# A change to a kernel

A Trainium2 kernel in raw Bass. Each change is traced through the code before it is run; then its result is given, and at the end why.

## The kernel

This version passes the check below. Parts that the changes do not touch are left out, as marked.

~~~python
from contextlib import ExitStack
import concourse.bass as bass
import numpy as np
from concourse import mybir
B = 1024
NF = 39
D = 32
K1 = 128
HALF = K1 // 2
HH = HALF // 2
K2 = 128
DC = 16
T1, T2 = 512, 256
P = 128
TILES = B // P
QUARTERS = 4
GT = 512
GB = GT // D
ACC = 256
QUAD = P // D
COPIES = P // NF
KX = COPIES * NF
HM = (NF + 1) // 2
IN_HALF = (HM, NF - HM)
GI = NF
GR = HALF + GI
GQ = 32
STEPS = P // QUAD
STEP = STEPS // QUARTERS
BLOCKS = [(0, 12, 0, 0, 0), (12, 24, 0, GQ, 0), (24, 36, 0, 2 * GQ, 0), (36, NF, 0, 3 * GQ, 0),
          (GQ, NF, GQ, 3 * GQ, NF - 36)]
GSLOTS = 12
NARR = 5
NPROD = 7
FIRST = 4
TURN_BEHIND = 2
ALU = mybir.AluOpType
ACT = mybir.ActivationFunctionType
AXIS = mybir.AxisListType
F32 = mybir.dt.float32
I32 = mybir.dt.int32
ARRAYS_OF = [(0, 1), (1, 2), (0, 2), (1, 3), (0, 3), (2, 3), (0, 4)]
LAST_USE = [max(k for k, of in enumerate(ARRAYS_OF) if a in of) for a in range(NARR)]
BASE_SETS = [(0, 1, 3, 10), (0, 4, 15, 20), (0, 6, 14, 27)]
LEFT_STEP = 17
HEAD = 2
EACH = 8
TURN_AT = (6, 11, 13)
WARM_UP = 6
GOES = 3
PART = NF // GOES
RING = 5
CUT = 2
def lookup_pairs(table_rows):
    fits = [f for f, rows in enumerate(table_rows) if rows % EACH == 0 and rows // EACH <= P]
    out = []
    for c in range(GOES):
        own = [f for f in fits if f // PART == c]
        out += [(own[i], own[i + 1]) for i in range(0, len(own) - 1, 2)]
    return out
def pieces():
    out = [(a, c * NF, base[a], NF) for a in range(1, 4) for c, base in enumerate(BASE_SETS)]
    return out + [(4, 0, LEFT_STEP, NF), (4, NF, 0, NF)]
def plan_products():
    fields = [[r % NF for r in range(KX)]] + [[None] * KX for _ in range(1, NARR)]
    for a, row, field, rows in pieces():
        fields[a][row:row + rows] = [(field + r) % NF for r in range(rows)]
    pair = [[(i, j) for i, j in zip(fields[a], fields[b]) if j is not None] for a, b in ARRAYS_OF]
    assert len({(min(p), max(p)) for rows in pair for p in rows}) == sum(map(len, pair)) == NF * (NF + 1) // 2
    return pair
ROWS_OF = [len(rows) for rows in plan_products()]
def constants():
    part = {"ident": np.eye(P, dtype=np.float32)}
    part["near"] = -(np.arange(P, dtype=np.float32)[:, None] + (EACH - 1) / (2 * EACH))
    part["row"] = np.tile(np.arange(EACH, dtype=np.float32), (P, 1))
    return part
def columns_of(part):
    at, out = 0, {}
    for name, a in part.items():
        out[name] = (at, at + a.shape[1])
        at += a.shape[1]
    return out, at
def build(nc, ap, out):
    cols, ncols = columns_of(constants())
    table_rows = [ap[f"tbl_{f}"].shape[0] for f in range(NF)]
    pairs = lookup_pairs(table_rows)
    lookups = [f for pair in pairs for f in pair]
    npairs = len(pairs)
    jobs = [(t, i) for t in range(HEAD) for i in range(npairs)]
    head_cuts = (0, 2, 5, npairs, npairs + (npairs + 1) // 2, len(jobs))
    table_cuts = list(range(0, npairs, 2)) + [npairs]
    with ExitStack() as ctx:
        def sb(name, shape, dt=F32):
            return ctx.enter_context(nc.sbuf_tensor(name, shape, dt))
        def bank(name):
            return ctx.enter_context(nc.psum_tensor(name, [P, 512], F32))
        def sem(name):
            return ctx.enter_context(nc.semaphore(name))
# ... lines 99 to 102 left out
        w_top1_z2 = sb("w_top1_z2", [P, T1])
        w_top1_z1 = sb("w_top1_z1", [HALF + DC, T1])
        w_top2 = sb("w_top2", [P, T1 // P, T2])
        w_top3 = sb("w_top3", [P, T2 // P])
        b_top1 = sb("b_top1", [P, T1 // P])
        b_top2 = sb("b_top2", [P, T2 // P])
        ids = sb("ids", [P, TILES, NF], I32)
        x = sb("x", [P, RING, PART, D])
        tok = sb("tok", [P, 2, STEPS, HALF + KX])
        x_apart = sb("x_apart", [P, 2, STEP, QUAD * GI])
        xt = sb("xt", [KX, 2, 2 * GT])
        arrays = sb("arrays", [KX, 2, NARR - 1, 2 * GT])
        prod = sb("prod", [P, 2, NPROD, 2 * GT])
        m_sum = sb("m_sum", [P, HM, P])
        g_sum = sb("g_sum", [P, GSLOTS, P])
        z2 = sb("z2", [P, P])
        z1_odd = sb("z1_odd", [HALF, P])
        small = sb("small", [P, 2, P])
        z1_dense = small[0:HALF + DC, :, :]
        y = small[3 * D:3 * D + 1, :, :]
        h1 = sb("h1", [P, T1 // P, P])
        h2 = sb("h2", [P, T2 // P, P])
        def rooms(of):
            taken = [0]
            def room(columns):
                taken[0] += columns
                assert taken[0] <= of.shape[-1]
                return of[:, taken[0] - columns:taken[0]]
            return room
        early = rooms(prod[:, 0, :, :].rearrange("p k n -> p (k n)"))
        late = rooms(prod[:, 1, :, :].rearrange("p k n -> p (k n)"))
        sums = rooms(m_sum[:, 0:HM - 1, :].rearrange("p m n -> p (m n)"))
        tables = late(len(lookups) * EACH * D).rearrange("p (f n) -> p f n", n=EACH * D)
        head_ids = [early(npairs * 2 * P), late(npairs * 2 * P)]
        one_hot = [sums(2 * P) for _ in range(2)]
        picked = [sums(2 * EACH * D) for _ in range(2)]
        row_of = late(HEAD * NF).bitcast(I32)
        row_mask = late(HEAD * NF * EACH).rearrange("p (t f c) -> p t f c", t=HEAD, c=EACH)
        w_pair_turned = early(NPROD * HALF).rearrange("p (k n) -> p k n", n=HALF)
        w_final1_turned = early(GSLOTS * HALF).rearrange("p (k n) -> p k n", n=HALF)
        def ids_of(lo, hi):
            t = lo // npairs
            return head_ids[t][:, (lo - t * npairs) * 2 * P:(hi - t * npairs) * 2 * P]
        acc = bank("acc")
        fresh = [bank("fresh0"), bank("fresh1")]
        misc = bank("misc")
        gram = ctx.enter_context(nc.psum_tensor("gram", [P, 4, 512], F32))
        last_z1 = gram[:, 0, :]
        last_h1 = [fresh[0][:, 0:P], fresh[1][:, 0:P], acc[:, 0:P], gram[:, 1, 0:P]]
        last_h2 = [misc[:, 0:P], gram[:, 2, 0:P]]
        def cf(name):
            return const[:, cols[name][0]:cols[name][1]]
        s_ids = sem("s_ids")
        s_head_ids = [sem(f"s_head_ids{i}") for i in range(len(head_cuts) - 1)]
        s_const = sem("s_const")
        s_table = [sem(f"s_table{i}") for i in range(len(table_cuts) - 1)]
        s_wpair = sem("s_wpair")
        s_wfinal1 = sem("s_wfinal1")
# ... lines 161 to 163 left out
        head_gathered = [sem(f"head_gathered{c}") for c in range(HEAD * GOES)]
        gathered = [sem(f"gathered{s}") for s in range(RING)]
# ... lines 166 to 169 left out
        rows_found = sem("rows_found")
        masks_ready = sem("masks_ready")
        one_hot_ready = sem("one_hot_ready")
        lookup_done = sem("lookup_done")
        picked_ready = sem("picked_ready")
        looked_up = sem("looked_up")
        fields_turned = sem("fields_turned")
        fields_copied = sem("fields_copied")
        apart_ready = sem("apart_ready")
        xtr_done = sem("xtr_done")
        xt_ready = sem("xt_ready")
        array_ready = [None] + [[sem(f"array_ready{a}_{s}") for s in range(2)] for a in range(1, NARR)]
        prod_ready = [sem(f"prod_ready{k}") for k in range(NPROD)]
        main_done = sem("main_done")
        hidden_turned = sem("hidden_turned")
        gram_done = [sem("gram_done_a"), sem("gram_done_b")]
        sums_kept = sem("sums_kept")
        last_kept = sem("last_kept")
# ... lines 188 to 201 left out
        y_ready = sem("y_ready")
        y_out = [sem("y_out0"), sem("y_out1")]
        block = ctx.enter_context(nc.Block())
        end = QUARTERS * TILES
        def jobs_up_to(t, c):
            return len([i for tile, i in jobs if tile < t or (tile == t and pairs[i][0] // PART <= c)])
        @block.sync
        def _(sp):
            sp.dma_start(ids[:, :, :], ap["ids"].rearrange("(t p) f -> p t f", p=P)).then_inc(s_ids, 16)
            def load_head_ids(i):
                lo, hi = head_cuts[i:i + 2]
                sp.dma_start(ids_of(lo, hi).bitcast(I32), ap["head_ids"][lo * 2 * P:hi * 2 * P].partition_broadcast(P))\
                  .then_inc(s_head_ids[i], 16)
            def load_tables(i):
                lo, hi = table_cuts[i:i + 2]
                sp.dma_start(tables[:, 2 * lo:2 * hi, :], ap["head_tables"][:, 2 * lo:2 * hi, :]).then_inc(s_table[i], 16)
            sp.dma_start(const[:, :], ap["const"]).then_inc(s_const, 16)
            for i in range(len(table_cuts) - 1):
                load_head_ids(i)
                load_tables(i)
            for i in range(len(table_cuts) - 1, len(head_cuts) - 1):
                load_head_ids(i)
            sp.dma_start(w_pair[:, :, :], ap["w_pair"]).then_inc(s_wpair, 16)
            sp.dma_start(w_pair_turned, ap["w_pair_turned"]).then_inc(s_wpair, 16)
            sp.dma_start(w_final1[:, :, :], ap["w_final1"]).then_inc(s_wfinal1, 16)
            sp.dma_start(w_final1_turned, ap["w_final1_turned"]).then_inc(s_wfinal1, 16)
            sp.dma_start(w_layer2[:, :, :], ap["w_layer2"]).then_inc(s_wlayer2, 16)
            sp.dma_start(w_top1_z1[0:HALF, :], ap["W_top1"][0:HALF, :]).then_inc(s_wtop, 16)
            sp.dma_start(w_top1_z2[:, :], ap["W_top1"][HALF:HALF + K2, :]).then_inc(s_wtop, 16)
            sp.dma_start(w_top1_z1[HALF:, :], ap["W_top1"][HALF + K2:, :]).then_inc(s_wtop, 16)
            sp.dma_start(w_top2[:, :, :], ap["W_top2"].rearrange("(k p) n -> p k n", p=P)).then_inc(s_wtop, 16)
            sp.dma_start(w_top3[:, :], ap["W_top3"]).then_inc(s_wtop, 16)
            sp.dma_start(b_top1[:, :], ap["b_top1"]).then_inc(s_wtop, 16)
            sp.dma_start(b_top2[:, :], ap["b_top2"]).then_inc(s_wtop, 16)
            def build_arrays(quarter):
                sp.wait_ge(xt_ready, 2 * (quarter + 1))
                for a, row, field, rows in pieces()[::2 if quarter < 2 else 1]:
                    if quarter >= 2:
                        sp.wait_ge(prod_ready[LAST_USE[a]], 2 * (quarter - 1))
                    sp.dma_start(arrays[row:row + rows, quarter % 2, a - 1, :], xt[field:field + rows, quarter % 2, :])\
                      .then_inc(array_ready[a][quarter % 2], 16)
            for quarter in range(end):
                build_arrays(quarter)
            sp.wait_ge(y_out[0], 16 * TILES // 2)
            sp.wait_ge(y_out[1], 16 * TILES // 2)
        @block.gpsimd
        def _(pool):
            pool.wait_ge(s_ids, 16)
            for t in range(TILES):
                for c in range(GOES):
                    part = GOES * t + c
                    if part >= RING:
                        pool.wait_ge(fields_turned, part - RING + 1)
                    for i in range(PART):
                        f = c * PART + i
                        if t < HEAD and f in lookups:
                            continue
                        pool.indirect_dma_start(
                            out=x[:, part % RING, i, :], out_offset=None, in_=ap[f"tbl_{f}"],
                            in_offset=bass.IndirectOffsetOnAxis(ap=ids[:, t, f:f + 1], axis=0),
                        ).then_inc(head_gathered[part] if t < HEAD else gathered[part % RING], 16)
        @block.tensor
        def _(pe):
            def look_up(at):
# ... lines 266 to 269 left out
                for k in range(2):
                    rows = table_rows[pairs[i][k]] // EACH
                    if at >= 2 and k == 0:
                        pe.wait_ge(picked_ready, at - 1)
                    last = nc.tensor.matmul(gram[:, at % 2, k * EACH * D:(k + 1) * EACH * D],
                                            one_hot[at % 2][0:rows, k * P:(k + 1) * P], tables[0:rows, 2 * i + k, :],
                                            start=True, stop=True)
                last.then_inc(lookup_done, 1)
            def transposes(quarter):
                t, q = divmod(quarter, QUARTERS)
                pe.wait_ge(fields_copied, 2 * (t + 1))
                for g in range(2):
                    if quarter >= 1:
                        pe.wait_ge(xt_ready, 2 * (quarter - 1) + g + 1)
                    for u in range(QUAD):
                        last = nc.tensor.transpose(fresh[g][0:KX, u * P:(u + 1) * P],
                                                   tok[:, t % 2, q * STEP + g * QUAD + u, HALF:], cf("ident"))
                    last.then_inc(xtr_done, 1)
            def hidden(quarter, k):
                if k == 0 and quarter >= 1:
                    pe.wait_ge(hidden_turned, quarter)
                rows = ROWS_OF[k]
                pe.wait_ge(prod_ready[k], 2 * quarter + 2)
                by_s = prod[0:rows, quarter % 2, k, :].rearrange("p (r s d) -> p s r d", s=QUAD, d=D)
                for half in range(2):
# ... lines 295 to 300 left out
            def gram_sums(quarter, g):
                t, q = divmod(quarter, QUARTERS)
                pe.wait_ge(hidden_turned, quarter + 1)
                pe.wait_ge(apart_ready, quarter + 1)
                if quarter == 0:
                    pe.wait_ge(picked_ready, len(jobs))
                else:
                    pe.wait_ge(sums_kept, quarter)
                for u in range(QUAD):
                    last = nc.tensor.matmul(gram[0:GR, 2 * g + u // 2, (u % 2) * QUAD * GI:(u % 2 + 1) * QUAD * GI],
                                            tok[:, t % 2, q * STEP + g * QUAD + u, 0:GR],
                                            x_apart[:, quarter % 2, g * QUAD + u, :], start=True, stop=True)
                last.then_inc(gram_done[g], 1)
            def layer2_z2(t):
                pe.wait_ge(sums_kept, QUARTERS * (t + 1) + (1 if t == TILES - 1 else 0))
                if t == 0:
                    pe.wait_ge(s_wlayer2, 16)
                for m in range(HM):
                    last = nc.tensor.matmul(misc[:, 0:P], w_layer2[:, m, :], m_sum[:, m, :],
                                            start=(m == 0), stop=(m == HM - 1))
                if t == TILES - 1:
                    last.then_inc(last_z2_done, 1)
            def layer2_z1(t, to=misc):
                if t == 0:
                    pe.wait_ge(final1_ready, 1)
                for m in range(GSLOTS):
                    c = m % 2
                    last = nc.tensor.matmul(to[c * HALF:(c + 1) * HALF, P:2 * P], w_final1[:, m, :],
                                            g_sum[:, m, :], start=(m < 2), stop=(m >= GSLOTS - 2))
                last.then_inc(z_done, 1)
# ... lines 331 to 342 left out
            def tower2(t):
                pe.wait_ge(h1_ready, t + 1)
                for c in range(T2 // P):
                    for k in range(T1 // P):
                        last = nc.tensor.matmul(misc[:, c * P:(c + 1) * P], w_top2[:, k, c * P:(c + 1) * P], h1[:, k, :],
                                                start=(k == 0), stop=(k == T1 // P - 1))
                last.then_inc(h2_done, 1)
            def tower3(t):
                pe.wait_ge(h2_ready, t + 1)
                for k in range(T2 // P):
                    last = nc.tensor.matmul(misc[0:1, 0:P], w_top3[:, k:k + 1], h2[:, k, :],
                                            start=(k == 0), stop=(k == T2 // P - 1))
                last.then_inc(y_done, 1)
# ... lines 356 to 365 left out
            for quarter in range(end):
# ... lines 367 to 376 left out
                if t >= 1 and q == 1:
                    layer2_z2(t - 1)
                    layer2_z1(t - 1)
                if t >= 1 and q == 2:
                    tower1(t - 1)
                if t >= 1 and q == 3:
                    tower2(t - 1)
                if 1 <= quarter < end - 1:
                    gram_sums(quarter - 1, 0)
                    gram_sums(quarter - 1, 1)
            def keep_warm(n):
                for _ in range(n):
                    nc.tensor.matmul(fresh[1][:, 0:P], cf("ident"), cf("ident"), start=True, stop=True)
            def last_tower1():
                pe.wait_ge(xt_ready, 2 * end)
                pe.wait_ge(z2_ready, TILES)
                pe.wait_ge(s_dense[(TILES - 1) % 2], 16 * (TILES // 2))
                for c in range(T1 // P):
                    nc.tensor.matmul(last_h1[c], w_top1_z2[:, c * P:(c + 1) * P], z2[:, :],
                                     start=True, stop=False)
                pe.wait_ge(z1_ready, TILES)
                for c in range(T1 // P):
                    nc.tensor.matmul(last_h1[c], w_top1_z1[:, c * P:(c + 1) * P],
                                     z1_dense[:, (TILES - 1) % 2, :], start=False, stop=True).then_inc(last_h1_done, 1)
            def last_tower2():
                for k in range(T1 // P):
                    pe.wait_ge(last_h1_ready[k % 2], k // 2 + 1)
                    for c in range(T2 // P):
                        last = nc.tensor.matmul(last_h2[c], w_top2[:, k, c * P:(c + 1) * P], h1[:, k, :],
                                                start=(k == 0), stop=(k == T1 // P - 1))
                last.then_inc(last_h2_done, 1)
            pe.wait_ge(xt_ready, 2 * end)
            keep_warm(3)
            tower3(TILES - 2)
# ... lines 411 to 424 left out
        def _(act):
            copy = ACT.Copy
            act.wait_ge(s_const, 16)
            def find_near(i):
                at = ids_of(*head_cuts[i:i + 2])
                act.wait_ge(s_head_ids[i], 16)
                nc.scalar.activation(at, at.bitcast(I32), ACT.Abs, bias=cf("near"), scale=1 / EACH).then_inc(near_ready, 1)
            def copy_fields(t, c0, c1):
                act.wait_ge(fields_turned, GOES * t + c1)
                lo, n = HALF + c0 * PART, (c1 - c0) * PART
                for k in range(1, COPIES):
                    last = nc.scalar.activation(tok[:, t % 2, :, lo + k * NF:lo + k * NF + n], tok[:, t % 2, :, lo:lo + n],
                                                copy)
                last.then_inc(fields_copied, 1)
            def set_apart(quarter):
                t, q = divmod(quarter, QUARTERS)
                act.wait_ge(fields_turned, GOES * (t + 1))
                if quarter == 0:
                    act.wait_ge(zeroed, 3)
                if quarter >= 2:
                    act.wait_ge(gram_done[1], quarter - 1)
                for s in range(QUAD):
                    last = nc.scalar.activation(
                        x_apart[s * D:(s + 1) * D, quarter % 2, :, s * GI:(s + 1) * GI],
                        tok[s * D:(s + 1) * D, t % 2, q * STEP:(q + 1) * STEP, HALF:GR], copy)
                last.then_inc(apart_ready, 1)
            def keep_transposes(quarter):
                for g in range(2):
                    act.wait_ge(xtr_done, 2 * quarter + g + 1)
                    if quarter >= 2:
                        act.wait_ge(prod_ready[LAST_USE[0]], 2 * (quarter - 1))
                    nc.scalar.activation(xt[:, quarter % 2, g * GT:(g + 1) * GT], fresh[g][0:KX, :], copy)\
                      .then_inc(xt_ready, 1)
            def keep_sums(quarter):
                act.wait_ge(gram_done[0], quarter + 1)
                act.wait_ge(gram_done[1], quarter + 1)
                if quarter == 0:
                    act.wait_ge(zeroed, 2)
                    act.wait_ge(looked_up, len(jobs))
                if quarter % QUARTERS == 0 and quarter >= QUARTERS:
                    act.wait_ge(z_done, quarter // QUARTERS)
                src = gram[:, :, 0:2 * QUAD * GI].rearrange("p h (b i) -> p i h b", i=GI)
                at = (quarter % QUARTERS) * 2 * GB
                for half, fields in enumerate(IN_HALF):
                    to = m_sum[half * HALF:(half + 1) * HALF, 0:fields, at:at + 2 * GB]
                    nc.scalar.activation(to.rearrange("p m (h b) -> p m h b", h=4),
                                         src[0:HALF, half * HM:half * HM + fields, :, :], copy)
                for lo, hi, row, part, slot in BLOCKS:
                    rows = min(GQ, NF - row)
                    to = g_sum[part:part + rows, slot:slot + hi - lo, at:at + 2 * GB]
                    last = nc.scalar.activation(to.rearrange("p m (h b) -> p m h b", h=4),
                                                src[HALF + row:HALF + row + rows, lo:hi, :, :], copy)
                last.then_inc(sums_kept, 1)
            def keep_last_m_sums(g):
                act.wait_ge(gram_done[g], end)
                src = gram[:, 2 * g:2 * g + 2, 0:2 * QUAD * GI].rearrange("p h (b i) -> p i h b", i=GI)
                at = (QUARTERS - 1) * 2 * GB + g * GB
                for half, fields in enumerate(IN_HALF):
                    to = m_sum[half * HALF:(half + 1) * HALF, 0:fields, at:at + GB]
                    last = nc.scalar.activation(to.rearrange("p m (h b) -> p m h b", h=2),
                                                src[0:HALF, half * HM:half * HM + fields, :, :], copy)
                last.then_inc(sums_kept, 1)
            def keep_z(t):
                act.wait_ge(z_done, t + 1)
                nc.scalar.activation(z1_odd[:, :], misc[HALF:P, P:2 * P], copy)
                nc.scalar.activation(z2[:, :], misc[:, 0:P], copy).then_inc(z2_ready, 1)
            def relu1(t):
                if t == 0:
                    act.wait_ge(s_wtop, 7 * 16)
                act.wait_ge(h1_done, t + 1)
                for c in range(T1 // P):
                    last = nc.scalar.activation(h1[:, c, :], misc[:, c * P:(c + 1) * P], ACT.Relu,
                                                bias=b_top1[:, c:c + 1])
                last.then_inc(h1_ready, 1)
            def relu2(t):
                act.wait_ge(h2_done, t + 1)
                for c in range(T2 // P):
                    last = nc.scalar.activation(h2[:, c, :], misc[:, c * P:(c + 1) * P], ACT.Relu,
                                                bias=b_top2[:, c:c + 1])
                last.then_inc(h2_ready, 1)
            def keep_y(t):
                act.wait_ge(y_done, t + 1)
                if t >= 2:
                    act.wait_ge(y_out[t % 2], 16 * (t // 2))
                nc.scalar.activation(y[0:1, t % 2, :].rearrange("p (s r) -> p r s", s=QUAD),
                                     misc[0:1, 0:P].rearrange("p (r s) -> p r s", s=QUAD), copy).then_inc(y_ready, 1)
            def load_dense(t):
                if t >= 2:
                    act.wait_ge(h1_done, t - 1)
                act.dma_start(z1_dense[HALF:, t % 2, :], ap["dense_t"][:, t * P:(t + 1) * P]).then_inc(s_dense[t % 2], 16)
            def store_y(t):
                act.wait_ge(y_ready, t + 1)
                act.dma_start(out[:, t * P:(t + 1) * P], y[0:1, t % 2, :]).then_inc(y_out[t % 2], 16)
            for i in range(len(head_cuts) - 1):
                find_near(i)
            copy_fields(0, 0, CUT)
            copy_fields(0, CUT, GOES)
            def build_half(quarter):
                act.wait_ge(xt_ready, 2 * (quarter + 1))
                for a, row, field, rows in pieces()[1::2]:
                    act.dma_start(arrays[row:row + rows, quarter % 2, a - 1, :], xt[field:field + rows, quarter % 2, :])\
                       .then_inc(array_ready[a][quarter % 2], 16)
            for quarter in range(2):
                keep_transposes(quarter)
                build_half(quarter)
            for quarter in range(end):
                t, q = divmod(quarter, QUARTERS)
                if q == 0:
                    load_dense(t)
                if quarter >= 2:
                    keep_sums(quarter - 2)
                if t + 1 < TILES and q == 2:
                    copy_fields(t + 1, CUT, GOES)
                set_apart(quarter)
                if t + 1 < TILES and q == 1:
                    copy_fields(t + 1, 0, CUT)
                if quarter + 2 < end:
                    keep_transposes(quarter + 2)
                if t >= 2 and q == 0:
                    keep_y(t - 2)
                    store_y(t - 2)
                if t >= 1 and q == 1:
                    keep_z(t - 1)
                if t >= 1 and q == 2:
# ... lines 549 to 558 left out
            nc.scalar.activation(z2[:, :], misc[:, 0:P], copy).then_inc(z2_ready, 1)
            act.wait_ge(z_done, TILES)
            nc.scalar.activation(z1_odd[:, :], last_z1[HALF:P, P:2 * P], copy).then_inc(last_z1_odd, 1)
            for c in range(0, T1 // P, 2):
# ... lines 563 to 565 left out
            act.wait_ge(last_h2_done, 1)
            nc.scalar.activation(h2[:, 0, :], last_h2[0], ACT.Relu, bias=b_top2[:, 0:1]).then_inc(last_h2_ready, 1)
            keep_y(TILES - 1)
            store_y(TILES - 1)
        @block.vector
        def _(dve):
            nc.vector.memset(m_sum[:, HM - 1, :], 0.0).then_inc(zeroed, 1)
            nc.vector.memset(g_sum[:, :, :], 0.0).then_inc(zeroed, 1)
            def find_rows():
                nc.vector.tensor_single_scalar(row_of, ids[:, 0:HEAD, :].rearrange("p t f -> p (t f)"), EACH - 1,
                                               ALU.bitwise_and).then_inc(rows_found, 1)
                dve.wait_ge(rows_found, 1)
                of = row_of.rearrange("p (t f c) -> p t f c", t=HEAD, c=1).to_broadcast([P, HEAD, NF, EACH])
                row = cf("row").rearrange("p (t f c) -> p t f c", t=1, f=1).to_broadcast([P, HEAD, NF, EACH])
                nc.vector.tensor_tensor(row_mask, of, row, ALU.is_equal).then_inc(masks_ready, 1)
            def match_ids(at):
                dve.wait_ge(near_ready, len([c for c in head_cuts if at >= c]))
                if at >= 2:
                    dve.wait_ge(lookup_done, at - 1)
                nc.vector.tensor_single_scalar(one_hot[at % 2], ids_of(at, at + 1), 0.5, ALU.is_lt)\
                  .then_inc(one_hot_ready, 1)
            def pick(at):
                t, i = jobs[at]
                f0, f1 = pairs[i]
                dve.wait_ge(lookup_done, at + 1)
                if at >= 2:
                    dve.wait_ge(looked_up, at - 1)
                mask = row_mask[:, t, f0:f1 + 1:f1 - f0, :].rearrange("p l (c d) -> p l c d", d=1)\
                                                           .to_broadcast([P, 2, EACH, D])
                nc.vector.tensor_tensor(picked[at % 2].rearrange("p (l c d) -> p l c d", l=2, c=EACH),
                                        gram[:, at % 2, :].rearrange("p (l c d) -> p l c d", l=2, c=EACH), mask, ALU.mult)\
                  .then_inc(picked_ready, 1)
            def keep_picked(at):
                t, i = jobs[at]
                f0, f1 = pairs[i]
                part = GOES * t + f0 // PART
                dve.wait_ge(picked_ready, at + 1)
                if part >= RING:
                    dve.wait_ge(fields_turned, part - RING + 1)
                i0, i1 = f0 % PART, f1 % PART
                nc.vector.tensor_reduce(x[:, part % RING, i0:i1 + 1:i1 - i0, :],
                                        picked[at % 2].rearrange("p (l c d) -> p l d c", l=2, c=EACH),
                                        AXIS.X, ALU.add).then_inc(looked_up, 1)
            def look_up(at):
                pick(at)
                if at + 2 < len(jobs):
                    match_ids(at + 2)
                keep_picked(at)
            def turn_fields(t, c):
                part = GOES * t + c
                if t < HEAD:
                    dve.wait_ge(head_gathered[part], 16 * len([i for i in range(PART) if c * PART + i not in lookups]))
                    dve.wait_ge(looked_up, jobs_up_to(t, c))
                else:
                    first = HEAD * GOES + (part - HEAD * GOES) % RING
                    dve.wait_ge(gathered[part % RING], 16 * PART * ((part - first) // RING + 1))
                if t >= 2:
                    dve.wait_ge(gram_done[1], QUARTERS * (t - 1))
                to = tok[:, t % 2, :, HALF + c * PART:HALF + (c + 1) * PART]
                nc.vector.transpose(to.rearrange("p r f -> p f r"), x[:, part % RING, :, :]).then_inc(fields_turned, 1)
            def turn_hidden(quarter):
                t, q = divmod(quarter, QUARTERS)
                dve.wait_ge(main_done, quarter + 1)
                for half in range(2):
                    last = nc.vector.transpose(tok[:, t % 2, q * STEP:(q + 1) * STEP, half * HH:(half + 1) * HH],
                                               acc[:, half * ACC:(half + 1) * ACC]
                                               .rearrange("p (r d) -> p r d", d=D))
                last.then_inc(hidden_turned, 1)
            def multiply(quarter, k):
                if k == 0:
                    dve.wait_ge(xt_ready, 2 * (quarter + 1))
                    if quarter == 1:
                        dve.wait_ge(looked_up, len(jobs))
                    if quarter >= 2:
                        dve.wait_ge(main_done, quarter - 1)
                else:
                    dve.wait_ge(prod_ready[k - 1], 2 * quarter + 2)
                rows = ROWS_OF[k]
                operands = []
                for of in ARRAYS_OF[k]:
                    if of:
                        loads = 16 * len([p for p in pieces() if p[0] == of])
                        dve.wait_ge(array_ready[of][quarter % 2], loads * (quarter // 2 + 1))
                        operands.append(arrays[0:rows, quarter % 2, of - 1, :])
                    else:
                        operands.append(xt[0:rows, quarter % 2, :])
                for g in range(2):
                    lo, hi = g * GT, (g + 1) * GT
                    nc.vector.tensor_tensor(prod[0:rows, quarter % 2, k, lo:hi], operands[0][:, lo:hi],
                                            operands[1][:, lo:hi], ALU.mult).then_inc(prod_ready[k], 1)
            def add_z1(t, of=misc):
                dve.wait_ge(z2_ready, t + 1)
                if t >= 2:
                    dve.wait_ge(h1_done, t - 1)
                nc.vector.tensor_tensor(z1_dense[0:HALF, t % 2, :], of[0:HALF, P:2 * P], z1_odd[:, :], ALU.add)\
                  .then_inc(z1_ready, 1)
            dve.wait_ge(s_const, 16)
            dve.wait_ge(s_ids, 16)
            find_rows()
            dve.wait_ge(masks_ready, 1)
            match_ids(0)
            match_ids(1)
            done = 0
            for c in range(GOES):
                for at in range(done, TURN_AT[c]):
                    look_up(at)
                done = TURN_AT[c]
                turn_fields(0, c)
            for at in range(done, done + 2):
                look_up(at)
            nc.vector.memset(x_apart[:, :, :, :], 0.0).then_inc(zeroed, 1)
            dve.wait_ge(s_wpair, 2 * 16)
            nc.vector.tensor_tensor(w_pair[:, :, :], w_pair[:, :, :], w_pair_turned, ALU.add).then_inc(w_ready, 1)
            dve.wait_ge(s_wfinal1, 2 * 16)
            nc.vector.tensor_tensor(w_final1[:, :, :], w_final1[:, :, :], w_final1_turned, ALU.add)\
              .then_inc(final1_ready, 1)
            for at in range(done + 2, len(jobs)):
                look_up(at)
            dve.wait_ge(one_hot_ready, len(jobs))
            dve.wait_ge(w_ready, 1)
            dve.wait_ge(final1_ready, 1)
            for k in range(NPROD):
                multiply(0, k)
            for quarter in range(end):
                t, q = divmod(quarter, QUARTERS)
                if t + 1 < TILES and q == 1:
                    for c in range(CUT):
                        turn_fields(t + 1, c)
                if t + 1 < TILES and q == 2:
                    for c in range(CUT, GOES):
                        turn_fields(t + 1, c)
                if quarter + 1 < end:
                    for k in range(NPROD):
                        multiply(quarter + 1, k)
                        if k == TURN_BEHIND:
                            turn_hidden(quarter)
                if t >= 1 and q == 1:
                    add_z1(t - 1)
            turn_hidden(end - 1)
            for g in range(2):
                dve.wait_ge(gram_done[g], end)
# ... lines 707 to 716 left out
            for c in range(1, T1 // P, 2):
                dve.wait_ge(last_h1_done, c + 1)
                nc.vector.tensor_scalar(h1[:, c, :], last_h1[c], b_top1[:, c:c + 1], 0.0,
                                        ALU.add, ALU.max).then_inc(last_h1_ready[1], 1)
            dve.wait_ge(last_h2_done, 1)
            nc.vector.tensor_scalar(h2[:, 1, :], last_h2[1], b_top2[:, 1:2], 0.0, ALU.add, ALU.max)\
              .then_inc(last_h2_ready, 1)
def kernel(**inputs):
    import concourse.bacc as bacc
    from concourse.bass_utils import run_bass_kernel_spmd
    def rows(a):
        return np.asarray(a)
    lookups = [f for pair in lookup_pairs([inputs[f"tbl_{f}"].shape[0] for f in range(NF)]) for f in pair]
# ... lines 730 to 744 left out
    for lo, hi, row, part, slot in BLOCKS:
        of = list(range(row, min(row + GQ, NF)))
        for c in range(lo, hi):
            w_final1[part:part + len(of), slot + c - lo] = w1[c, of, HALF:]
            if c >= GQ and row == 0:
                w_final1_turned[part:part + len(of), slot + c - lo] = w1[of, c, HALF:]
    dense = rows(inputs["dense_ctx"]).T.reshape(DC, TILES, QUAD, STEPS).transpose(0, 1, 3, 2)
    arrays = {
        "ids": rows(inputs["ids"]),
        "head_ids": np.concatenate([rows(inputs["ids"])[:P, lookups].T.reshape(-1),
                                    rows(inputs["ids"])[P:2 * P, lookups].T.reshape(-1)]),
        "const": np.concatenate(list(constants().values()), 1),
        "w_pair": w_pair, "w_pair_turned": w_pair_turned, "w_layer2": w_layer2, "w_final1": w_final1,
        "w_final1_turned": w_final1_turned,
        "W_top1": rows(inputs["W_top1"]), "W_top2": rows(inputs["W_top2"]),
        "W_top3": np.ascontiguousarray(rows(inputs["W_top3"]).reshape(T2 // P, P).T),
        "b_top1": np.ascontiguousarray(rows(inputs["b_top1"]).reshape(T1 // P, P).T),
        "b_top2": np.ascontiguousarray(rows(inputs["b_top2"]).reshape(T2 // P, P).T),
        "dense_t": np.ascontiguousarray(dense).reshape(DC, B),
    }
    for f in range(NF):
        arrays[f"tbl_{f}"] = rows(inputs[f"tbl_{f}"])
    head_tables = np.zeros((P, len(lookups), EACH * D), np.float32)
# ... lines 768 to 772 left out
    ap = {k: nc.dram_tensor(f"in_{k}", a.shape, mybir.dt.from_np(a.dtype), kind="ExternalInput").ap()
          for k, a in arrays.items()}
    out = nc.dram_tensor("out", (1, B), F32, kind="ExternalOutput").ap()
# ... lines 776 to 779 left out
~~~

## The check

Each version is built for the chip and then run in the instruction-level simulator with its race detector on. The run must end, and the outputs must be finite and agree with the reference within bounds. A version can fail by a data race, a semaphore race, a deadlock, NaN or inf, wrong values, a read of memory that it has not written, or a refusal by the build. The simulator fills memory that was never written with NaN and refuses most reads of bytes that still belong to an earlier tile. The race detector takes semaphore waits and drains, with what follows from them, as order. Queue order serves between TensorE's matmuls and transposes, except in the row-tile case below; on another engine it does not order a compute instruction's write after an earlier compute instruction's read, whatever the distance. It also counts as data races, when nothing orders them, two engines on one PSUM bank and 32-partition quadrant, reads included; two matmuls from different row tiles of one tiling mode into one bank and quadrant; and two Pool instructions in which different Q7 cores both read or both write the same 16 partitions, the cores being counted from each operand's start partition. A wait on an engine's compute instruction covers its earlier compute instructions. Most reads of SBUF or PSUM bytes last written under another tensor's name are refused, padding included.

## Change 1, to the kernel above

~~~diff
--- before.py
+++ after.py
@@ -34,12 +34,14 @@
 NPROD = 7
 FIRST = 4
 TURN_BEHIND = 2
+FIND_IN = 0
 ALU = mybir.AluOpType
 ACT = mybir.ActivationFunctionType
 AXIS = mybir.AxisListType
 F32 = mybir.dt.float32
 I32 = mybir.dt.int32
 ARRAYS_OF = [(0, 1), (1, 2), (0, 2), (1, 3), (0, 3), (2, 3), (0, 4)]
+ROOMS = [2] * (NARR - 1) + [1]
 LAST_USE = [max(k for k, of in enumerate(ARRAYS_OF) if a in of) for a in range(NARR)]
 BASE_SETS = [(0, 1, 3, 10), (0, 4, 15, 20), (0, 6, 14, 27)]
 LEFT_STEP = 17
@@ -87,6 +89,8 @@
     lookups = [f for pair in pairs for f in pair]
     npairs = len(pairs)
     jobs = [(t, i) for t in range(HEAD) for i in range(npairs)]
+    kept = pairs[-1]
+    assert kept[0] // PART == GOES - 1
     head_cuts = (0, 2, 5, npairs, npairs + (npairs + 1) // 2, len(jobs))
     table_cuts = list(range(0, npairs, 2)) + [npairs]
     with ExitStack() as ctx:
@@ -109,9 +113,15 @@
         ids = sb("ids", [P, TILES, NF], I32)
         x = sb("x", [P, RING, PART, D])
         tok = sb("tok", [P, 2, STEPS, HALF + KX])
+        kept_tables = sb("kept_tables", [P, 2, EACH * D])
+        kept_ids = sb("kept_ids", [P, 2 * P])
+        kept_mask = sb("kept_mask", [P, TILES - HEAD, 2, EACH])
+        kept_one_hot = sb("kept_one_hot", [P, 2 * P])
+        kept_picked = sb("kept_picked", [P, 2 * EACH * D])
         x_apart = sb("x_apart", [P, 2, STEP, QUAD * GI])
         xt = sb("xt", [KX, 2, 2 * GT])
-        arrays = sb("arrays", [KX, 2, NARR - 1, 2 * GT])
+        arrays = sb("arrays", [KX, 2, NARR - 2, 2 * GT])
+        left = sb("left", [KX, 2 * GT])
         prod = sb("prod", [P, 2, NPROD, 2 * GT])
         m_sum = sb("m_sum", [P, HM, P])
         g_sum = sb("g_sum", [P, GSLOTS, P])
@@ -137,6 +147,7 @@
         one_hot = [sums(2 * P) for _ in range(2)]
         picked = [sums(2 * EACH * D) for _ in range(2)]
         row_of = late(HEAD * NF).bitcast(I32)
+        kept_row_of = late(2 * (TILES - HEAD)).bitcast(I32)
         row_mask = late(HEAD * NF * EACH).rearrange("p (t f c) -> p t f c", t=HEAD, c=EACH)
         w_pair_turned = early(NPROD * HALF).rearrange("p (k n) -> p k n", n=HALF)
         w_final1_turned = early(GSLOTS * HALF).rearrange("p (k n) -> p k n", n=HALF)
@@ -150,6 +161,8 @@
         last_z1 = gram[:, 0, :]
         last_h1 = [fresh[0][:, 0:P], fresh[1][:, 0:P], acc[:, 0:P], gram[:, 1, 0:P]]
         last_h2 = [misc[:, 0:P], gram[:, 2, 0:P]]
+        def room_of(a, quarter):
+            return arrays[:, quarter % 2, a - 1] if a < NARR - 1 else left
         def cf(name):
             return const[:, cols[name][0]:cols[name][1]]
         s_ids = sem("s_ids")
@@ -173,12 +186,21 @@
         lookup_done = sem("lookup_done")
         picked_ready = sem("picked_ready")
         looked_up = sem("looked_up")
+        s_kept_tables = sem("s_kept_tables")
+        s_kept_ids = sem("s_kept_ids")
+        kept_rows_found = sem("kept_rows_found")
+        kept_mask_ready = sem("kept_mask_ready")
+        kept_near = sem("kept_near")
+        kept_one_hot_ready = sem("kept_one_hot_ready")
+        kept_found = sem("kept_found")
+        kept_picked_ready = sem("kept_picked_ready")
+        kept_looked_up = sem("kept_looked_up")
         fields_turned = sem("fields_turned")
         fields_copied = sem("fields_copied")
         apart_ready = sem("apart_ready")
         xtr_done = sem("xtr_done")
         xt_ready = sem("xt_ready")
-        array_ready = [None] + [[sem(f"array_ready{a}_{s}") for s in range(2)] for a in range(1, NARR)]
+        array_ready = [None] + [[sem(f"array_ready{a}_{s}") for s in range(ROOMS[a])] for a in range(1, NARR)]
         prod_ready = [sem(f"prod_ready{k}") for k in range(NPROD)]
         main_done = sem("main_done")
         hidden_turned = sem("hidden_turned")
@@ -205,6 +227,9 @@
         end = QUARTERS * TILES
         def jobs_up_to(t, c):
             return len([i for tile, i in jobs if tile < t or (tile == t and pairs[i][0] // PART <= c)])
+        def gathers_of(part):
+            t, c = divmod(part, GOES)
+            return PART - len([f for f in (lookups if t < HEAD else kept) if f // PART == c])
         @block.sync
         def _(sp):
             sp.dma_start(ids[:, :, :], ap["ids"].rearrange("(t p) f -> p t f", p=P)).then_inc(s_ids, 16)
@@ -225,6 +250,7 @@
             sp.dma_start(w_pair_turned, ap["w_pair_turned"]).then_inc(s_wpair, 16)
             sp.dma_start(w_final1[:, :, :], ap["w_final1"]).then_inc(s_wfinal1, 16)
             sp.dma_start(w_final1_turned, ap["w_final1_turned"]).then_inc(s_wfinal1, 16)
+            sp.dma_start(kept_tables[:, :, :], ap["head_tables"][:, len(lookups) - 2:, :]).then_inc(s_kept_tables, 16)
             sp.dma_start(w_layer2[:, :, :], ap["w_layer2"]).then_inc(s_wlayer2, 16)
             sp.dma_start(w_top1_z1[0:HALF, :], ap["W_top1"][0:HALF, :]).then_inc(s_wtop, 16)
             sp.dma_start(w_top1_z2[:, :], ap["W_top1"][HALF:HALF + K2, :]).then_inc(s_wtop, 16)
@@ -235,11 +261,11 @@
             sp.dma_start(b_top2[:, :], ap["b_top2"]).then_inc(s_wtop, 16)
             def build_arrays(quarter):
                 sp.wait_ge(xt_ready, 2 * (quarter + 1))
-                for a, row, field, rows in pieces()[::2 if quarter < 2 else 1]:
-                    if quarter >= 2:
-                        sp.wait_ge(prod_ready[LAST_USE[a]], 2 * (quarter - 1))
-                    sp.dma_start(arrays[row:row + rows, quarter % 2, a - 1, :], xt[field:field + rows, quarter % 2, :])\
-                      .then_inc(array_ready[a][quarter % 2], 16)
+                for a, row, field, rows in pieces():
+                    if quarter >= ROOMS[a]:
+                        sp.wait_ge(prod_ready[LAST_USE[a]], 2 * (quarter - ROOMS[a] + 1))
+                    sp.dma_start(room_of(a, quarter)[row:row + rows, :], xt[field:field + rows, quarter % 2, :])\
+                      .then_inc(array_ready[a][quarter % ROOMS[a]], 16)
             for quarter in range(end):
                 build_arrays(quarter)
             sp.wait_ge(y_out[0], 16 * TILES // 2)
@@ -254,7 +280,7 @@
                         pool.wait_ge(fields_turned, part - RING + 1)
                     for i in range(PART):
                         f = c * PART + i
-                        if t < HEAD and f in lookups:
+                        if f in (lookups if t < HEAD else kept):
                             continue
                         pool.indirect_dma_start(
                             out=x[:, part % RING, i, :], out_offset=None, in_=ap[f"tbl_{f}"],
@@ -275,9 +301,24 @@
                                             one_hot[at % 2][0:rows, k * P:(k + 1) * P], tables[0:rows, 2 * i + k, :],
                                             start=True, stop=True)
                 last.then_inc(lookup_done, 1)
+            def find_kept(t):
+                n = t - HEAD
+                if n == 0:
+                    pe.wait_ge(s_kept_tables, 16)
+                pe.wait_ge(kept_one_hot_ready, n + 1)
+                pe.wait_ge(xt_ready, 2 * (QUARTERS * (t - 1) + FIND_IN + 2) + 1)
+                for k in range(2):
+                    rows = table_rows[kept[k]] // EACH
+                    last = nc.tensor.matmul(fresh[0][:, k * EACH * D:(k + 1) * EACH * D],
+                                            kept_one_hot[0:rows, k * P:(k + 1) * P], kept_tables[0:rows, k, :],
+                                            start=True, stop=True)
+                last.then_inc(kept_found, 1)
             def transposes(quarter):
                 t, q = divmod(quarter, QUARTERS)
                 pe.wait_ge(fields_copied, 2 * (t + 1))
+                found = min((quarter - FIND_IN - 3) // QUARTERS, TILES - HEAD)
+                if found >= 1:
+                    pe.wait_ge(kept_picked_ready, found)
                 for g in range(2):
                     if quarter >= 1:
                         pe.wait_ge(xt_ready, 2 * (quarter - 1) + g + 1)
@@ -384,6 +425,8 @@
                 if 1 <= quarter < end - 1:
                     gram_sums(quarter - 1, 0)
                     gram_sums(quarter - 1, 1)
+                if HEAD <= t + 1 < TILES and q == FIND_IN:
+                    find_kept(t + 1)
             def keep_warm(n):
                 for _ in range(n):
                     nc.tensor.matmul(fresh[1][:, 0:P], cf("ident"), cf("ident"), start=True, stop=True)
@@ -429,6 +472,16 @@
                 at = ids_of(*head_cuts[i:i + 2])
                 act.wait_ge(s_head_ids[i], 16)
                 nc.scalar.activation(at, at.bitcast(I32), ACT.Abs, bias=cf("near"), scale=1 / EACH).then_inc(near_ready, 1)
+            def load_kept_ids(t):
+                n = t - HEAD
+                if n >= 1:
+                    act.wait_ge(kept_one_hot_ready, n)
+                act.dma_start(kept_ids[:, :].bitcast(I32), ap["kept_ids"][n * 2 * P:(n + 1) * 2 * P].partition_broadcast(P))\
+                   .then_inc(s_kept_ids, 16)
+            def find_kept_near(t):
+                act.wait_ge(s_kept_ids, 16 * (t - HEAD + 1))
+                nc.scalar.activation(kept_ids[:, :], kept_ids[:, :].bitcast(I32), ACT.Abs, bias=cf("near"),
+                                     scale=1 / EACH).then_inc(kept_near, 1)
             def copy_fields(t, c0, c1):
                 act.wait_ge(fields_turned, GOES * t + c1)
                 lo, n = HALF + c0 * PART, (c1 - c0) * PART
@@ -519,23 +572,21 @@
                 find_near(i)
             copy_fields(0, 0, CUT)
             copy_fields(0, CUT, GOES)
-            def build_half(quarter):
-                act.wait_ge(xt_ready, 2 * (quarter + 1))
-                for a, row, field, rows in pieces()[1::2]:
-                    act.dma_start(arrays[row:row + rows, quarter % 2, a - 1, :], xt[field:field + rows, quarter % 2, :])\
-                       .then_inc(array_ready[a][quarter % 2], 16)
-            for quarter in range(2):
-                keep_transposes(quarter)
-                build_half(quarter)
+            keep_transposes(0)
+            keep_transposes(1)
             for quarter in range(end):
                 t, q = divmod(quarter, QUARTERS)
                 if q == 0:
                     load_dense(t)
+                if HEAD <= t + 2 < TILES and q == QUARTERS - 2:
+                    load_kept_ids(t + 2)
+                if HEAD <= t + 1 < TILES and q == 0:
+                    find_kept_near(t + 1)
                 if quarter >= 2:
                     keep_sums(quarter - 2)
+                set_apart(quarter)
                 if t + 1 < TILES and q == 2:
                     copy_fields(t + 1, CUT, GOES)
-                set_apart(quarter)
                 if t + 1 < TILES and q == 1:
                     copy_fields(t + 1, 0, CUT)
                 if quarter + 2 < end:
@@ -578,6 +629,43 @@
                 of = row_of.rearrange("p (t f c) -> p t f c", t=HEAD, c=1).to_broadcast([P, HEAD, NF, EACH])
                 row = cf("row").rearrange("p (t f c) -> p t f c", t=1, f=1).to_broadcast([P, HEAD, NF, EACH])
                 nc.vector.tensor_tensor(row_mask, of, row, ALU.is_equal).then_inc(masks_ready, 1)
+            def find_kept_rows():
+                f0, f1 = kept
+                of = kept_row_of.rearrange("p (t f) -> p t f", f=2)
+                nc.vector.tensor_single_scalar(of, ids[:, HEAD:, f0:f1 + 1:f1 - f0], EACH - 1, ALU.bitwise_and)\
+                  .then_inc(kept_rows_found, 1)
+                dve.wait_ge(kept_rows_found, 1)
+                row = cf("row").rearrange("p (t f c) -> p t f c", t=1, f=1).to_broadcast([P, TILES - HEAD, 2, EACH])
+                nc.vector.tensor_tensor(kept_mask[:, :, :, :], of.rearrange("p t (f c) -> p t f c", c=1)
+                                        .to_broadcast([P, TILES - HEAD, 2, EACH]), row, ALU.is_equal)\
+                  .then_inc(kept_mask_ready, 1)
+            def match_kept(t):
+                n = t - HEAD
+                dve.wait_ge(kept_near, n + 1)
+                if n >= 1:
+                    dve.wait_ge(kept_found, n)
+                nc.vector.tensor_single_scalar(kept_one_hot[:, :], kept_ids[:, :], 0.5, ALU.is_lt)\
+                  .then_inc(kept_one_hot_ready, 1)
+            def pick_kept(t):
+                n = t - HEAD
+                dve.wait_ge(kept_found, n + 1)
+                if n == 0:
+                    dve.wait_ge(kept_mask_ready, 1)
+                else:
+                    dve.wait_ge(kept_looked_up, n)
+                mask = kept_mask[:, n, :, :].rearrange("p l (c d) -> p l c d", d=1).to_broadcast([P, 2, EACH, D])
+                nc.vector.tensor_tensor(kept_picked[:, :].rearrange("p (l c d) -> p l c d", l=2, c=EACH),
+                                        fresh[0][:, :].rearrange("p (l c d) -> p l c d", l=2, c=EACH), mask, ALU.mult)\
+                  .then_inc(kept_picked_ready, 1)
+            def keep_kept(t):
+                n = t - HEAD
+                part = GOES * t + GOES - 1
+                dve.wait_ge(kept_picked_ready, n + 1)
+                dve.wait_ge(fields_turned, part - RING + 1)
+                i0, i1 = kept[0] % PART, kept[1] % PART
+                nc.vector.tensor_reduce(x[:, part % RING, i0:i1 + 1:i1 - i0, :],
+                                        kept_picked[:, :].rearrange("p (l c d) -> p l d c", l=2, c=EACH),
+                                        AXIS.X, ALU.add).then_inc(kept_looked_up, 1)
             def match_ids(at):
                 dve.wait_ge(near_ready, len([c for c in head_cuts if at >= c]))
                 if at >= 2:
@@ -614,11 +702,13 @@
             def turn_fields(t, c):
                 part = GOES * t + c
                 if t < HEAD:
-                    dve.wait_ge(head_gathered[part], 16 * len([i for i in range(PART) if c * PART + i not in lookups]))
+                    dve.wait_ge(head_gathered[part], 16 * gathers_of(part))
                     dve.wait_ge(looked_up, jobs_up_to(t, c))
                 else:
                     first = HEAD * GOES + (part - HEAD * GOES) % RING
-                    dve.wait_ge(gathered[part % RING], 16 * PART * ((part - first) // RING + 1))
+                    dve.wait_ge(gathered[part % RING], 16 * sum(gathers_of(p) for p in range(first, part + 1, RING)))
+                    if c == GOES - 1:
+                        dve.wait_ge(kept_looked_up, t - HEAD + 1)
                 if t >= 2:
                     dve.wait_ge(gram_done[1], QUARTERS * (t - 1))
                 to = tok[:, t % 2, :, HALF + c * PART:HALF + (c + 1) * PART]
@@ -638,15 +728,13 @@
                         dve.wait_ge(looked_up, len(jobs))
                     if quarter >= 2:
                         dve.wait_ge(main_done, quarter - 1)
-                else:
-                    dve.wait_ge(prod_ready[k - 1], 2 * quarter + 2)
                 rows = ROWS_OF[k]
                 operands = []
                 for of in ARRAYS_OF[k]:
                     if of:
                         loads = 16 * len([p for p in pieces() if p[0] == of])
-                        dve.wait_ge(array_ready[of][quarter % 2], loads * (quarter // 2 + 1))
-                        operands.append(arrays[0:rows, quarter % 2, of - 1, :])
+                        dve.wait_ge(array_ready[of][quarter % ROOMS[of]], loads * (quarter // ROOMS[of] + 1))
+                        operands.append(room_of(of, quarter)[0:rows, :])
                     else:
                         operands.append(xt[0:rows, quarter % 2, :])
                 for g in range(2):
@@ -662,6 +750,7 @@
             dve.wait_ge(s_const, 16)
             dve.wait_ge(s_ids, 16)
             find_rows()
+            find_kept_rows()
             dve.wait_ge(masks_ready, 1)
             match_ids(0)
             match_ids(1)
@@ -697,6 +786,12 @@
                 if quarter + 1 < end:
                     for k in range(NPROD):
                         multiply(quarter + 1, k)
+                        if HEAD <= t + 1 < TILES and q == FIND_IN + 1 and k == 0:
+                            pick_kept(t + 1)
+                        if HEAD <= t + 1 < TILES and q == FIND_IN + 1 and k == 1:
+                            keep_kept(t + 1)
+                        if HEAD <= t + 1 < TILES and q == FIND_IN and k == TURN_BEHIND:
+                            match_kept(t + 1)
                         if k == TURN_BEHIND:
                             turn_hidden(quarter)
                 if t >= 1 and q == 1:
@@ -753,6 +848,8 @@
         "ids": rows(inputs["ids"]),
         "head_ids": np.concatenate([rows(inputs["ids"])[:P, lookups].T.reshape(-1),
                                     rows(inputs["ids"])[P:2 * P, lookups].T.reshape(-1)]),
+        "kept_ids": np.concatenate([rows(inputs["ids"])[t * P:(t + 1) * P, lookups[-2:]].T.reshape(-1)
+                                    for t in range(HEAD, TILES)]),
         "const": np.concatenate(list(constants().values()), 1),
         "w_pair": w_pair, "w_pair_turned": w_pair_turned, "w_layer2": w_layer2, "w_final1": w_final1,
         "w_final1_turned": w_final1_turned,
~~~

### Trace

1. The hunks in order.
- Constants: `FIND_IN`, and `ROOMS` = [2,2,2,2,1]. `kept = pairs[-1]`, with an assert.
- SBUF: five `kept_*` tensors. `arrays` goes from 4 to 3 slots, and `left` is single. `kept_row_of` joins the `late` room.
- `room_of`, nine `kept` semaphores, `array_ready[4]` with one entry, `gathers_of`.
- SP: loads `kept_tables`; `build_arrays` takes all pieces.
- Pool: skips the kept fields in every tile.
- PE: `find_kept` into `fresh[0]`; `transposes` waits on `kept_picked_ready`.
- ACT: `load_kept_ids`, `find_kept_near`; `build_half` removed; `set_apart` before `copy_fields(t+1, CUT, GOES)`.
- DVE: `find_kept_rows`, `match_kept`, `pick_kept`, `keep_kept`; new counts in `turn_fields`; the `prod_ready[k - 1]` wait removed from `multiply`.
- Host: `kept_ids`.

2. Space. The kept tensors add 2048 + 1024 + 384 + 1024 + 2048 = 6528 B per partition. `arrays` loses 8192 and `left` adds 4096, so growth is 2432 B. Printed tensors before the change sum to 193920 B. Four tensors are declared in lines left out; from their uses, const takes 548, `w_pair` 1792, `w_final1` 3072 and `w_layer2` 10240 B, giving about 209572 B. After: about 212004 B, plus roughly 100 B of padding, against about 208 KiB usable, as the Trainium skill gives it for SBUF. It fits by under 1 KiB, on inferred shapes.

3. Does `late` hold `kept_row_of`? `late` has 7168 columns. The passing code runs `look_up` to `done + 2` = 15 jobs, so npairs is at least 8; 768 columns per pair plus 78 + 624 allow at most 8. 6144 + 702 + 12 = 6858 columns. It fits. With 16 jobs, `kept` is the eighth pair; its group depends on the table sizes, which the assert tests but no printed line gives.

4. Single slot `left`. Piece 4 has two DMAs, 32 increments per quarter, writing rows 0..77, and `ROWS_OF[6]` is 78. At quarter 0 there is no wait. At quarter 1 SP waits `prod_ready[6]` ≥ 2, that is, both halves of `multiply(0, 6)`; at quarter 31 it waits ≥ 62. DVE waits 32*(quarter+1). Only one quarter's pair is in flight per semaphore, since the next pair follows a product that waited for the previous one. Can SP stall the others? Piece 4 is last in `pieces()`, and `multiply(q, 0..5)` needs only arrays 1 to 3, already issued. No cycle. Those arrays wait `2 * (quarter - 1)`, as before.

5. Removal of `build_half`. SP now issues every piece of quarters 0 and 1 after `xt_ready` 2 and 4, so the removed ACT wait has its equivalent. `xt` is overwritten in `keep_transposes(quarter)` after `prod_ready[6]` ≥ 2*(quarter-1); that product, with its DVE predecessors, waited for every array load reading the old `xt`. Ordered.

6. What rested on the removed `prod_ready[k - 1]` wait? Could `multiply` now race with an earlier DVE access? `prod` slot reuse is covered at k = 0 by `main_done, quarter - 1`, which PE raises after consuming the older products. For quarter 0 the `early` room's readers are closed by `one_hot_ready`, `w_ready` and `final1_ready`. For quarter 1 the `late` room, `kept_row_of` included, is closed by `looked_up, len(jobs)`, a later DVE instruction than the kept mask. Within a quarter the seven products write different slots and read no product. `turn_hidden` has its own `main_done` wait, which also covers the older gram reads of `tok`. Nothing is left open.

7. `fresh[0]` ownership. In iteration 4t (t = 1..6), `find_kept(t+1)` waits `xt_ready` ≥ 2*(4t+2)+1, so ACT has finished reading the first half of quarter 4t+2. For t = 1 that is 13, the seventh quarter's first copy. `transposes(4t+3)` computes found = 4t // 4 = t, the count `pick_kept(t+1)` produces. Quarter 7 gives 1; quarter 27 gives 6; quarter 31 is capped at 6. ACT reads `fresh[0]` next only after `xtr_done` of those transposes, so DVE and ACT never share the bank. The PSUM page's collision rule for reads against reads is therefore met. Both matmuls fill all 128 partitions and 512 columns.

8. Does this cycle? `find_kept` needs `match_kept`, issued inside `multiply(4t+1)` at k = 2, before `turn_hidden(4t)`; it needs only `kept_near` and `kept_found` of the tile before. `pick_kept` follows `multiply(4t+2, 0)`, which needs `main_done` 4t+1 and `xt_ready` 2*(4t+3). `transposes(4t+3)` waits on it, and nothing before `pick_kept` needs quarter 4t+3. ACT's `keep_transposes(4t+2)` in iteration 4t needs `multiply(4t, 6)`, from DVE's earlier iteration. The PE call of `transposes` in the main loop is left out; the ACT order implies quarter+2 at iteration quarter, before `find_kept`, and then no cycle forms.

9. `kept_ids` chain. The load for tile 2 (n = 0) comes at tile 0, q = 2; tile 3's load waits `kept_one_hot_ready` ≥ 1, which implies ACT's in-place write and DVE's read are over. `find_kept_near(t+1)` waits 16*t, the number of loads so far. `kept_one_hot` is rewritten after `kept_found, n`. The last tile, 7, has n = 5: load wait 5, `s_kept_ids` 96. Host order is 256 ids per tile, both fields in turn, matching `k * P`.

10. `pick_kept` and `keep_kept`. `kept_mask` is waited for at n = 0. `kept_picked` is rewritten after `kept_looked_up, n` and read after `kept_picked_ready, n + 1`. This matters because the VectorE page says the drain does not make a same-engine read-after-write safe. `x` slot: part = 3t'+2, and `fields_turned` ≥ part-4 frees it; for t' = 2, part 8 needs 4, with tile 1 fully turned by then. Pool writes other fields of that slot under the same condition.

11. `turn_fields` counts. Group 2 gathers 11 fields for t ≥ 2, the others 13. Part 13 has first = 8; part 8 is group 2 and part 13 is group 1: 11 + 13 = 24, times 16. Pool's issue skips exactly those two. The third group also waits `kept_looked_up, t - 1`, raised in the preceding q = 1 iteration.

12. Operands. `kept_tables` reads the last two slots of `head_tables`, the same values as job 7's; the mask and activation forms match those for the head. At q == 2, where its order changes, the moved `set_apart` waits on older gram and field events only, so the new order delays nothing it needs. The new DVE operands all start at partition 0.

13. Forecast: no fault was found. The riskiest new access is `find_kept` writing `fresh[0]` between two transposes; the `xt_ready` wait closes it in front and `pe.wait_ge(kept_picked_ready, found)` behind. Doubt remains over tight SBUF space and the unprinted PE order. The version should pass.

Verdict before the run: it passes the check (chance of passing: 86 in 100).

### Result

The version passed the check. It also gave the right result on a Trainium2 chip.

## Why change 1 passed

A near version deadlocked:

~~~text
DeadlockException: Deadlock detected!
simulate(): machine quiescent with 5 timeline(s) still parked — deadlock:
  Core 0: PE is stuck at I-4736 (EventSemaphore, just before kernel.py:326): kept_picked_ready (Sem145) is 6 and must be >= 7. Everything found on this core that adds to it has run; DVE I-6993 (TensorTensor, kernel.py:657) is the last in program order.
  Core 0: DVE is stuck at I-7145 (EventSemaphore, just before kernel.py:748): z2_ready (Sem180) is 6 and must be >= 7. ACT I-5878 (Activation, kernel.py:543) would add 1, but comes 5 instructions after I-5871, where ACT is stuck; 1 more instruction would add to it.
[cut]
~~~

From that version to this one:

~~~diff
--- before.py
+++ after.py
@@ -317,5 +317,5 @@
                 t, q = divmod(quarter, QUARTERS)
                 pe.wait_ge(fields_copied, 2 * (t + 1))
-                found = (quarter - FIND_IN - 3) // QUARTERS
+                found = min((quarter - FIND_IN - 3) // QUARTERS, TILES - HEAD)
                 if found >= 1:
                     pe.wait_ge(kept_picked_ready, found)
~~~

The place most easily broken is the hand-over of `fresh[0]` between `transposes` and the kept-field lookup. `find_kept` first waits until ACT has copied the bank out (`pe.wait_ge(xt_ready, 2 * (QUARTERS * (t - 1) + FIND_IN + 2) + 1)`), and the next transposes wait `kept_picked_ready` until DVE has read it.

That second wait needs a count that is really reached. `pick_kept(t + 1)` is issued under `HEAD <= t + 1 < TILES`, for tiles 2 to 7, so the semaphore ends at 6. Uncapped, (quarter - 3) // 4 gives 6 for quarters 27 to 30 and 7 at quarter 31, the last one. `min(..., TILES - HEAD)` holds it at 6.

The near version lacked only that cap. Its message shows PE parked on `kept_picked_ready`, 6 where 7 is needed, with every known increment already run. DVE is parked on `z2_ready` behind ACT, itself stuck; these are likely consequences of PE's stop. The rule comes from the code and the message: a wait above the total of all increments never ends. The passing version ran in the simulator and, as a separate result, was right on the chip; no chip result is shown for the near version.

The trace in hindsight. Step 7 decided it: it worked out `found` at quarters 7, 27 and 31 and noted the cap at 6. Step 2 used inferred shapes for tensors in left-out lines, step 3 inferred the number of pairs, and step 8 inferred the unprinted order of PE's `transposes` call. The pass settles that the program fits and that no cycle forms; it does not confirm the exact byte total.

To carry over. When a wait's target is computed from a loop index, evaluate it on the last trip and compare it with the total number of increments that the producer's own loop condition allows.
